# A change to a kernel

A Trainium2 kernel in Tile for eight cores. Each change is traced through the code before it is run; then its result is given, and at the end why.

## The inputs

From the reference program:

~~~python
kernel_name = 'mk_conv_preact_d1_conv_nchw256_40c0e1'
_drawn_inputs = setup_float32
def setup_float32(seed: int = 0):
    np.random.seed(seed)
    _w = jnp.asarray
    def _rec_inputs():
        import jax
        import jax.numpy as jnp
        _gk = jax.random.key(0)
        x = -0.0003929 + 0.9999 * jax.random.normal(jax.random.fold_in(_gk, 1), (4, 256, 256, 64), jnp.float32)
        return x
    x = _rec_inputs()
    def _L0_conv_setup():
        import jax, jax.numpy as jnp
        import numpy as np
        from jax import lax
        def _dct_mat(N):
            n = np.arange(N)
            k = np.arange(N)[:, None]
            return jnp.asarray(2.0 * np.cos(np.pi * (2 * n + 1) * k / (2 * N)), jnp.float32)
        def _idct_mat(N):
            n = np.arange(N)[:, None]
            k = np.arange(N)
            w = np.ones(N)
            w[0] = 0.5
            return jnp.asarray(w * np.cos(np.pi * (2 * n + 1) * k / (2 * N)) / N, jnp.float32)
        def _l2norm(x, eps=1e-12):
            n = jnp.sqrt(jnp.sum(x * x, axis=-1, keepdims=True))
            return x / jnp.maximum(n, eps)
        key = jax.random.key(0)
        ks = jax.random.split(key, 10)
        B, H, W, C = (4, 256, 256, 64)
        heads, dim_head = (4, 16)
        hd = heads * dim_head
        s = 0.05
        return {'x_input': jax.random.normal(ks[0], (B, H, W, C), jnp.float32), 'Wq': jax.random.normal(ks[1], (C, hd), jnp.float32) * s, 'Wk': jax.random.normal(ks[2], (C, hd), jnp.float32) * s, 'Wv': jax.random.normal(ks[3], (C, hd), jnp.float32) * s, 'rescale': jnp.ones((heads, 1, 1), jnp.float32), 'proj_w': jax.random.normal(ks[4], (hd, C), jnp.float32) * s, 'proj_b': jnp.zeros((C,), jnp.float32), 'c1a_w': jax.random.normal(ks[5], (C, C, 1, 1), jnp.float32) * s, 'c1b_w': jax.random.normal(ks[6], (C, 1, 3, 3), jnp.float32) * s, 'c2_w': jax.random.normal(ks[7], (C, C, 1, 1), jnp.float32) * s, 'coef_emb': jax.random.uniform(ks[8], (H, W), jnp.float32)}
    _L0_conv_all = _L0_conv_setup()
    _L0_conv_in = {k: v for k, v in _L0_conv_all.items() if k in ('Wq', 'Wk', 'Wv', 'rescale', 'proj_w', 'proj_b', 'c1a_w', 'c1b_w', 'c2_w', 'coef_emb', )}
    del _L0_conv_all
    return {
        "x": x,
        "L0_conv_Wq": _L0_conv_in["Wq"],
        "L0_conv_Wk": _L0_conv_in["Wk"],
        "L0_conv_Wv": _L0_conv_in["Wv"],
        "L0_conv_rescale": _L0_conv_in["rescale"],
        "L0_conv_proj_w": _L0_conv_in["proj_w"],
        "L0_conv_proj_b": _L0_conv_in["proj_b"],
        "L0_conv_c1a_w": _L0_conv_in["c1a_w"],
        "L0_conv_c1b_w": _L0_conv_in["c1b_w"],
        "L0_conv_c2_w": _L0_conv_in["c2_w"],
        "L0_conv_coef_emb": _L0_conv_in["coef_emb"],
    }
def setup_float32(seed=0):
    import zlib
    import numpy as np
    out = dict(_drawn_inputs(seed))
    spreads = {'L0_conv_rescale': (1.0, 0.6), 'L0_conv_proj_b': (0.0, 0.8)}
    factors = {'L0_conv_Wq': 8.0,
     'L0_conv_Wk': 8.0,
     'L0_conv_Wv': 6.187,
     'L0_conv_proj_w': 6.238,
     'L0_conv_c1a_w': 8.0,
     'L0_conv_c1b_w': 8.0}
    for name, (base, spread) in spreads.items():
        noise = np.random.default_rng([zlib.crc32(name.encode()), seed]).standard_normal(out[name].shape)
        drawn = base * np.exp(spread * noise) if base else spread * noise
        out[name] = jnp.asarray(drawn.astype(out[name].dtype))
    for name, factor in factors.items():
        out[name] = (out[name] * factor).astype(out[name].dtype)
    return out
def setup_inputs():
    return {k: jnp.asarray(v).astype(jnp.bfloat16) for k, v in setup_float32(0).items()}
~~~

## The kernel

This version passes the check below. Lines that stand in the diff are not repeated here, as marked.

~~~python
# ... lines 1 to 4 stand in the diff
import concourse.tile as tile
from concourse import mybir
from concourse.libnrt import PhysicalAddress
from concourse.replica_groups import get_dma_mask_from_physical, logical_to_physical_core_id
BF = mybir.dt.bfloat16
F32 = mybir.dt.float32
ACT = mybir.ActivationFunctionType
ALU = mybir.AluOpType
AX = mybir.AxisListType
POOL = mybir.EngineType.Pool
SP = mybir.EngineType.SP
H = W = 256
C = 64
R = 64
NP = 33
KB = 1024
def input_shard_spec():
    return {
        "x": ("core_a", None, None, None),
        "L0_conv_coef_emb": (("core_b", "hbm"), None),
    }
def _row_of():
    rows = np.zeros(R, np.int64)
    for q in range(4):
        for i in range(8):
            for j in range(2):
                rows[(q * 8 + i) * 2 + j] = q * 16 + j * 8 + i
    return rows
def _constants():
    n = np.arange(H)
    dct = 2.0 * np.cos(np.pi * (2 * n + 1) * n[:, None] / (2 * H))
    wgt = np.ones(H)
    wgt[0] = 0.5
    idct = wgt * np.cos(np.pi * (2 * n[:, None] + 1) * n / (2 * H)) / H
    rows = _row_of()
    mht = np.zeros((8, 128, 2, R + 2), np.float32)
    for core in range(8):
        g = core % 4
        ks = list(64 * g + rows) + [64 * g + 64, 64 * g - 1]
        for col, k in enumerate(ks):
            if 0 <= k < H:
                mht[core, :, :, col] = dct[k].reshape(2, 128).T
    mwt = dct.T.reshape(2, 128, W).transpose(1, 0, 2)
    iwt = idct.T.reshape(2, 128, W).transpose(1, 0, 2)
    iht = np.zeros((128, 2, H))
    for kt in range(2):
        for half in range(2):
            ks = 64 * (2 * kt + half) + rows
            iht[half * 64:half * 64 + 64, kt, :] = idct[:, ks].T
    bf = ml_dtypes.bfloat16
    grp = (np.arange(128)[:, None] // 8 == np.arange(128)[None, :] // 8).astype(np.float32)
    p = np.arange(128)
    mask = np.stack([(p // 16) % 2 == 0, (p // 16) % 2 == 1], 1).astype(np.float32)
    headsel = np.zeros((4, 128), np.float32)
    for q in range(128):
        headsel[(q % 64) // 16, q] = 1.0
    ident32 = (p[:, None] % 32 == np.arange(32)[None, :]).astype(np.float32)
    hmask = np.zeros((128, 2, 32), np.float32)
    for h2 in range(2):
        hmask[:, h2, h2 * 16:h2 * 16 + 16] = 1.0
    return dict(
        mht=mht, mwt=mwt.astype(bf), iwt=iwt.astype(bf), iht=iht.astype(bf),
        grpb=grp.astype(bf), grpf=grp, mask=mask, headsel=headsel.astype(bf),
        ident=np.eye(128).astype(bf), ident32=ident32, hmask=hmask.astype(bf),
    )
def kernel(tc: tile.TileContext, ins: dict, outs: list) -> None:
    nc = tc.nc
    V, S, G, T, Y = nc.vector, nc.scalar, nc.gpsimd, nc.tensor, nc.sync
# ... lines 73 to 80 stand in the diff
        tc.psum_pool(name="ps", bufs=4) as pp,
    ):
        def ps():
            return pp.tile([128, 1024], F32, name="ps", tag="ps")
# ... lines 85 to 90 stand in the diff
            t = cp.tile(shape, dt, name=name)
            (eng or S).dma_start(out=t[:], in_=src)
            return t
        grpb = load("grpb", [128, 128], BF, cst["grpb"][:])
        grpf = load("grpf", [128, 128], F32, cst["grpf"][:])
        mwt = load("mwt", [128, 2, W], BF, cst["mwt"][:])
        iwt = load("iwt", [128, 2, W], BF, cst["iwt"][:])
        iht = load("iht", [128, 2, H], BF, cst["iht"][:])
        mask = load("mask", [128, 2], F32, cst["mask"][:])
        headsel = load("headsel", [4, 128], BF, cst["headsel"][:])
        ident = load("ident", [128, 128], BF, cst["ident"][:])
        ident32 = load("ident32", [128, 32], F32, cst["ident32"][:])
        hmask = load("hmask", [128, 2, 32], BF, cst["hmask"][:])
        wqk = cp.tile([128, 128], BF, name="wqk")
        wv = cp.tile([128, 64], BF, name="wv")
        pw = cp.tile([128, 64], BF, name="pw")
        pb16 = cp.tile([128, 1], BF, name="pb16")
        wn = cp.tile([64, 2, 2, 64], BF, name="wn")
        wd16 = cp.tile([128, 2, 9], BF, name="wd16")
        resc = cp.tile([4, 1], BF, name="resc")
        for j in range(2):
            sl = slice(j * 64, j * 64 + 64)
            S.dma_start(out=wqk[sl, 0:64], in_=ins["L0_conv_Wq"][:])
            S.dma_start(out=wqk[sl, 64:128], in_=ins["L0_conv_Wk"][:])
            S.dma_start(out=wv[sl, :], in_=ins["L0_conv_Wv"][:])
            S.dma_start(out=pw[sl, :], in_=ins["L0_conv_proj_w"][:])
            S.dma_start(out=pb16[sl, :], in_=ins["L0_conv_proj_b"][:].rearrange("(c o) -> c o", o=1))
            S.dma_start(out=wn[:, 0, j, :], in_=ins["L0_conv_c1a_w"][:].rearrange("o i a b -> o (i a b)"))
            S.dma_start(out=wn[:, 1, j, :], in_=ins["L0_conv_c2_w"][:].rearrange("o i a b -> o (i a b)"))
        for q in range(4):
            S.dma_start(out=wd16[q * 32:q * 32 + 32], in_=ins["L0_conv_c1b_w"][:].rearrange("(u c) o a b -> c u (o a b)", u=2))
        S.dma_start(out=resc[:], in_=ins["L0_conv_rescale"][:].rearrange("h a b -> h (a b)"))
        pt = ps()
        T.matmul(pt[:, 0:64], wn[:, 0].rearrange("o j i -> o (j i)"), ident[0:64, 0:64], start=True, stop=True)
        T.matmul(pt[:, 64:128], wn[:, 1].rearrange("o j i -> o (j i)"), ident[0:64, 0:64], start=True, stop=True)
        T.matmul(pt[:, 128:129], headsel[:], resc[:], start=True, stop=True)
        c1aT = cp.tile([128, 64], BF, name="c1aT")
        c2T = cp.tile([128, 128], BF, name="c2T")
        V.tensor_copy(c1aT[:], pt[:, 0:64])
        V.memset(c2T[:], 0.0)
        V.tensor_copy(c2T[0:64, 0:64], pt[0:64, 64:128])
        V.tensor_copy(c2T[64:128, 64:128], pt[64:128, 64:128])
        rescp = cp.tile([128, 1], F32, name="rescp")
        V.tensor_copy(rescp[:], pt[:, 128:129])
        pb = cp.tile([128, 1], F32, name="pb")
        V.tensor_copy(pb[:], pb16[:])
        wdf = cp.tile([128, 2, 9], F32, name="wdf")
        V.tensor_copy(wdf[:], wd16[:])
        wd = cp.tile([128, 2, 9, 32], BF, name="wd")
        for u in range(2):
            for t in range(9):
                V.tensor_scalar(wd[:, u, t, :], ident32[:], wdf[:, u, t:t + 1], None, ALU.mult)
        p2 = cp.tile([128, 2, 64], BF, name="p2")
        for h2 in range(2):
# ... lines 145 to 202 stand in the diff
                for c0 in range(0, C, 14):
                    n = min(14, C - c0)
                    nb = 2
                    per = n // 2
                    pt = ps()
                    for ci in range(n):
# ... lines 209 to 219 stand in the diff
                n = min(4, NP - i0)
                pt = ps()
                for ii in range(n):
                    for wt in range(2):
                        T.matmul(pt[:, ii * 256:ii * 256 + 256], tt[:, wt, 2 * (i0 + ii):2 * (i0 + ii) + 2, :].rearrange("p r c -> p (r c)"), mwt[:, wt, :], start=(wt == 0), stop=(wt == 1))
                if n == 4:
                    S.activation(X[:, i0 // 8, :, i0 % 8:i0 % 8 + 4, :].rearrange("p b i k -> p i b k"),
                                 pt[:].rearrange("p (i b k) -> p i b k", i=4, b=32), ACT.Copy)
                else:
                    S.activation(Xe[:], pt[:, 0:256], ACT.Copy)
# ... lines 230 to 241 stand in the diff
                            cb = 2 * (t * 4 + k) + h
                            for j in range(2):
# ... lines 244 to 293 stand in the diff
            az = big("az", [128, 129, 32], BF, 145)
            G.memset(az[:, :, 0:16], 0.0)
            V.tensor_tensor(az[:, 0:128, 16:32], sf, bc_last(sume[:], 16), ALU.mult)
            Ht = big("Ht", [128, 2, 18, 258], BF, 0)
            G.memset(Ht[:, :, :, 0:1], 0.0)
            G.memset(Ht[:, :, :, 257:258], 0.0)
            for rp in range(4):
                for u in range(2):
                    pt = ps()
                    for q in range(4):
                        for j in range(2):
                            T.matmul(pt[q * 32:q * 32 + 32, j * 512:j * 512 + 512], c1aT[j * 64:j * 64 + 64, u * 32:u * 32 + 32],
                                     xrows(slice(j * 64, j * 64 + 64), q, 2 * rp, 2), start=True, stop=True,
                                     tile_position=(j * 64, q * 32))
                    for j in range(2):
                        S.activation(Ht[:, u, 1 + j * 8 + 2 * rp:3 + j * 8 + 2 * rp, 1:257],
                                     pt[:, j * 512:j * 512 + 512].rearrange("p (r w) -> p r w", r=2), ACT.Gelu)
            pt = ps()
            for q in range(4):
                for u in range(2):
                    top = X[64:128, q - 1, :, 7, :] if q > 0 else Xe[64:128, :]
                    bot = X[0:64, q + 1, :, 0, :] if q < 3 else Xe[0:64, :]
                    T.matmul(pt[q * 32:q * 32 + 32, u * 256:u * 256 + 256], c1aT[64:128, u * 32:u * 32 + 32], top,
                             start=True, stop=True, tile_position=(64, q * 32))
                    T.matmul(pt[q * 32:q * 32 + 32, 512 + u * 256:512 + u * 256 + 256], c1aT[0:64, u * 32:u * 32 + 32], bot,
                             start=True, stop=True, tile_position=(0, q * 32))
            S.activation(Ht[:, :, 0, 1:257], pt[:, 0:512].rearrange("p (u w) -> p u w", u=2), ACT.Gelu)
            S.activation(Ht[:, :, 17, 1:257], pt[:, 512:1024].rearrange("p (u w) -> p u w", u=2), ACT.Gelu)
            XH = big("XH", [128, 4, 8, W], BF, 97)
            XHq = XH[:].rearrange("p q i w -> p q (i w)")
            for rp in range(4):
                pts = [ps(), ps()]
                for tap in range(9):
                    dy, dx = tap // 3, tap % 3
                    for g in range(4):
                        for q in range(4):
                            cg = (g + q) % 4
                            j, u = cg // 2, cg % 2
                            r0 = j * 8 + 2 * rp + dy
                            T.matmul(pts[q // 2][cg * 32:cg * 32 + 32, (q % 2) * 512:(q % 2) * 512 + 512],
                                     wd[q * 32:q * 32 + 32, u, tap, :],
                                     Ht[q * 32:q * 32 + 32, u, r0:r0 + 2, dx:dx + 256],
                                     start=(tap == 0), stop=(tap == 8), tile_position=(q * 32, cg * 32))
                for qh in range(2):
                    h1b = big("h1b", [128, 2, 512], BF, 51, bufs=2)
                    xc = big("xc", [128, 2, 512], BF, 55, bufs=2)
                    h2t = big("h2t", [128, 2, 512], BF, 59, bufs=2)
                    S.activation(h1b[:].rearrange("p a b -> p (a b)"), pts[qh][:], ACT.Gelu)
                    sl = slice(2 * qh, 2 * qh + 2)
                    cl = slice(rp * 512, rp * 512 + 512)
                    for a in range(2):
                        V.tensor_tensor(xc[:, a].rearrange("p (i b k) -> p i b k", i=2, b=32),
                                        h1b[:, a].rearrange("p (i b k) -> p i b k", i=2, b=32),
                                        xrows(slice(0, 128), 2 * qh + a, 2 * rp, 2), ALU.add)
                    pt = ps()
# ... lines 349 to 355 stand in the diff
                    pt = ps()
                    for q in range(4):
                        for j in range(2):
                            T.matmul(pt[q * 32:q * 32 + 32, j * 512:j * 512 + 512], wv[j * 64:j * 64 + 64, hp * 32:hp * 32 + 32],
                                     xrows(slice(j * 64, j * 64 + 64), q, 2 * rp, 2), start=True, stop=True,
                                     tile_position=(j * 64, q * 32))
                    S.activation(Vt[:, hp, :, 2 * rp:2 * rp + 2, :].rearrange("p j r w -> p j (r w)"),
                                 pt[:].rearrange("p (j z) -> p j z", j=2), ACT.Copy)
            azf = az[:].rearrange("p a b -> p (a b)")
            zt = big("zt", [128, 2, 32, 128], BF, 64)
            coef4 = ins["L0_conv_coef_emb"]
            for kwt in range(2):
                us = []
                for oo in range(2):
                    o = kwt * 2 + oo
                    U = big("U", [128, 2, 2, 8, 64], BF, 129, bufs=2)
                    for j in range(2):
                        pt = ps()
                        for cbk in range(8):
                            cb = o * 8 + cbk
                            for h2 in range(2):
# ... lines 377 to 383 stand in the diff
                                                 tile_position=((j * 2 + hp) * 32, q * 32))
                        (V.tensor_copy if j == 0 else S.copy)(U[:, j].rearrange("p a b c -> p (a b c)"), pt[:])
                    us.append(U)
                for qh in range(2):
                    D = big("D", [128, 2, 8, 128], BF, 137, bufs=2)
                    cf = big("cf", [128, 2, 8, 128], BF, 185.5)
                    for j in range(2):
                        for qq in range(2):
                            r0 = (2 * qh + qq) * 16 + j * 8
                            Y.dma_start(out=cf[j * 64:j * 64 + 64, qq], in_=coef4[r0:r0 + 8, kwt * 128:kwt * 128 + 128].rearrange("(o r) w -> o r w", o=1).to_broadcast([64, 8, 128]))
                    for oo in range(2):
                        pt = ps()
                        for cbk in range(8):
                            cb = (kwt * 2 + oo) * 8 + cbk
                            for hp in range(2):
                                for qq in range(2):
                                    q = 2 * qh + qq
                                    for j in range(2):
                                        T.matmul(pt[j * 64:j * 64 + 64, qq * 512:qq * 512 + 512].rearrange("p (i w) -> p i w", i=8)[:, :, cbk * 8:cbk * 8 + 8],
                                                 us[oo][q * 32:q * 32 + 32, j, hp, cbk, :],
                                                 Vt[q * 32:q * 32 + 32, hp, j, :, cb * 8:cb * 8 + 8], start=(hp == 0), stop=(hp == 1),
                                                 tile_position=(q * 32, j * 64))
                        for qq in range(2):
                            w0 = kwt * 128 + oo * 64
                            V.scalar_tensor_tensor(D[:, qq, :, oo * 64:oo * 64 + 64], pt[:, qq * 512:qq * 512 + 512].rearrange("p (i w) -> p i w", i=8),
                                                   pb[:], XH[:, 2 * qh + qq, :, w0:w0 + 64], ALU.add, ALU.subtract)
# ... lines 410 to 416 stand in the diff
                            pi = i0 + ii
                            o = pt[:, ii * 128:ii * 128 + 128]
                            ws = slice(kwt * 128, kwt * 128 + 128)
                            T.matmul(o, XH[:, 2 * qh + pi // 8, pi % 8, ws], ident[:], start=True, stop=False)
                            T.matmul(o, D[:, pi // 8, pi % 8, :], ident[:], start=False, stop=True)
                        S.copy(zt[:, kwt, qh * 16 + i0:qh * 16 + i0 + 8, :].rearrange("p a b -> p (a b)"), pt[:])
            yt = big("yt", [128, 4, 64, 32], BF, 113)
            zr = zt[:].rearrange("p t a (j c) -> p t c (a j)", j=2)
            for c0 in range(0, 32, 4):
                pt = ps()
                for ci in range(4):
                    for kwt in range(2):
                        for s in range(2):
                            T.matmul(pt[s * 64:s * 64 + 64, ci * 256:ci * 256 + 256], zr[:, kwt, s * 32 + c0 + ci, :], iwt[:, kwt, :],
                                     start=(kwt == 0), stop=(kwt == 1))
                dst = yt[:, :, :, c0:c0 + 4].rearrange("p g n c -> p c (g n)")
                if (c0 // 4) % 2:
                    V.tensor_copy(dst, pt[:].rearrange("p (c n) -> p c n", c=4))
# ... lines 435 to 476 stand in the diff
                        if r == 0:
                            got = 0
                            for s in range(1, 8):
# ... lines 480 to 497 stand in the diff
            return a
        def bc_last(ap, n):
            sh = list(ap.shape)
            names = "abcd"[:len(sh) - 1]
# ... lines 502 to 508 stand in the diff
~~~

## The check

Each version is built for the chip and then run in the instruction-level simulator with its race detector on. The run must end, and the outputs must be finite and agree with the reference within bounds. A version can fail by a data race, a semaphore race, a deadlock, NaN or inf, wrong values, a read of memory that it has not written, or a refusal by the build. The simulator fills memory that was never written with NaN and refuses most reads of bytes that still belong to an earlier tile. Tile gives a tile its slot at its first write; tiles of one tag take their slots in the order in which the code first writes them, while other ready work may be reordered; a deadlock over slots is found when the kernel is built.

## Change 1, to the kernel above

~~~diff
--- before.py
+++ after.py
@@ -1,4 +1,3 @@
-import math
 import ml_dtypes
 import numpy as np
 import concourse.bass as bass
@@ -73,8 +72,7 @@
     x_d = ins["x"]
     out_d = outs[0]
     cst = {k: nc.inline_tensor(np.ascontiguousarray(v), name="cst_" + k) for k, v in _constants().items()}
-    gath = nc.dram_tensor("gath", [2, 7, 4, 128, 2, 16 * C], BF)
-    eps_ln = 16.0 * math.log(2.0)
+    gath = nc.dram_tensor("gath", [2, 7, 4, 128, 32 * C], BF)
     with (
         tc.sbuf_pool(name="const", bufs=1) as cp,
         tc.sbuf_pool(name="big", bufs=1) as bp,
@@ -85,6 +83,12 @@
         def big(name, shape, dt, off, bufs=1):
             return bp.tile(shape, dt, name=name, tag=name, offset=int(off * KB), bufs=bufs)
         pid_s = Y.partition_id()
+        pid_a = S.partition_id()
+        xq = big("xq", [128, W * C], BF, 97)
+        for k in range(4):
+            for b in range(2):
+                Y.dma_start(out=xq[b * 64:b * 64 + 64, k * 4096:k * 4096 + 4096],
+                            in_=x_d[b][bass.ds((pid_s % 4) * 64, 64), k * 64:k * 64 + 64, :].rearrange("p w c -> p (w c)"))
         mht = cp.tile([128, 2, R + 2], F32, name="mht")
         Y.dma_start(out=mht[:], in_=cst["mht"][bass.ds(pid_s, 1)].rearrange("o p t k -> p (o t) k"))
         def load(name, shape, dt, src, eng=None):
@@ -145,58 +149,80 @@
             V.tensor_scalar(p2[:, h2, :], pw[:], mask[:, h2:h2 + 1], None, ALU.mult)
         ones1 = cp.tile([128, 1], BF, name="ones1")
         V.memset(ones1[:], 1.0)
-        def phase(p):
+        def load_x(p):
             x = big("x", [128, 2, W * C], BF, 0)
             xv = x_d[p].rearrange("(t p) w c -> p t (w c)", p=128)
             for k in range(8):
                 t, cc = k % 2, k // 2
                 Y.dma_start(out=x[:, t, cc * 4096:cc * 4096 + 4096], in_=xv[:, t, cc * 4096:cc * 4096 + 4096])
-            ND = 14
-            st6 = cp.tile([128, 2, ND, 6], F32, name="st6")
-            aacc = cp.tile([128, 2, 3], F32, name="aacc")
-            sums = cp.tile([128, 2, 2], F32, name="sums")
-            mv = cp.tile([128, 2, 2], F32, name="mv")
-            junk = big("junk", [128, 3072], BF, 64)
-            sm = cp.tile([128, 2, 8], F32, name="sm")
-            mhr = cp.tile([128, 2, R + 2], BF, name="mhr")
-            mhf = cp.tile([128, 2, R + 2], F32, name="mhf")
-            mbc = cp.tile([128, 2, 128], F32, name="mbc")
-            for t in range(2):
-                for k in range(ND):
-                    V.bn_stats(st6[:, t, k, :], x[:, t, k * 512:k * 512 + 512])
-                gp = ps()
-                for k in range(18):
-                    o = ND * 512 + k * 512
-                    T.matmul(gp[:, 0:512], grpb[:], x[:, t, o:o + 512], start=(k == 0), stop=(k == 17))
-                for k in range(3):
-                    o = ND * 512 + k * 3072
-                    S.activation(junk[:], x[:, t, o:o + 3072], ACT.Square, accum_out=aacc[:, t, k:k + 1])
-                V.bn_aggr(mv[:, t, :], st6[:, t].rearrange("p a b -> p (a b)"))
-                nd = float(ND * 512)
-                V.tensor_scalar(sums[:, t, 0:1], mv[:, t, 0:1], nd, None, ALU.mult)
-                V.tensor_tensor(sm[:, t, 0:1], mv[:, t, 0:1], mv[:, t, 0:1], ALU.mult)
-                V.tensor_tensor(sm[:, t, 0:1], sm[:, t, 0:1], mv[:, t, 1:2], ALU.add)
-                V.tensor_reduce(sm[:, t, 1:2], aacc[:, t, :], AX.X, ALU.add)
-                V.scalar_tensor_tensor(sums[:, t, 1:2], sm[:, t, 0:1], nd, sm[:, t, 1:2], ALU.mult, ALU.add)
-                V.tensor_reduce(sm[:, t, 2:3], gp[:, 0:512], AX.X, ALU.add)
-                gq = ps()
-                T.matmul(gq[:, 0:2], grpf[:], sums[:, t, :], start=True, stop=True)
-                inv = 1.0 / (8 * W * C)
-                V.tensor_tensor(sm[:, t, 3:4], gq[:, 0:1], sm[:, t, 2:3], ALU.add)
-                V.tensor_scalar(sm[:, t, 3:4], sm[:, t, 3:4], inv, None, ALU.mult)
-                V.tensor_tensor(sm[:, t, 4:5], sm[:, t, 3:4], sm[:, t, 3:4], ALU.mult)
-                V.scalar_tensor_tensor(sm[:, t, 5:6], gq[:, 1:2], inv, sm[:, t, 4:5], ALU.mult, ALU.subtract)
-                V.tensor_scalar(sm[:, t, 5:6], sm[:, t, 5:6], 0.0, 1e-5, ALU.max, ALU.add)
-            S.activation(sm[:, :, 6], sm[:, :, 5], ACT.Ln)
-            S.activation(sm[:, :, 7], sm[:, :, 6], ACT.Exp, scale=-0.5)
+            return x
+        x_first = load_x(0)
+        st6 = cp.tile([128, 16, 6], F32, name="st6")
+        aacc = cp.tile([128, 4], F32, name="aacc")
+        sums = cp.tile([128, 2], F32, name="sums")
+        mv = cp.tile([128, 2], F32, name="mv")
+        sm = cp.tile([128, 8], F32, name="sm")
+        ms = cp.tile([128, 2], F32, name="ms")
+        rx = cp.tile([128, 2, 2, 2], F32, name="rx")
+        junk = big("junk", [128, 2048], BF, 129)
+        gp = ps()
+        for k in range(4):
+            for m in range(4):
+                o = k * 4096 + m * 512
+                V.bn_stats(st6[:, k * 4 + m, :], xq[:, o:o + 512])
+                T.matmul(gp[:, 0:512], grpb[:], xq[:, o + 2048:o + 2560], start=(k + m == 0), stop=(k + m == 6))
+            S.activation(junk[:], xq[:, k * 4096 + 2048:k * 4096 + 4096], ACT.Square, accum_out=aacc[:, k:k + 1])
+        V.bn_aggr(mv[:], st6[:].rearrange("p a b -> p (a b)"))
+        nd = 16.0 * 512
+        V.tensor_scalar(sums[:, 0:1], mv[:, 0:1], nd, None, ALU.mult)
+        V.tensor_tensor(sm[:, 0:1], mv[:, 0:1], mv[:, 0:1], ALU.mult)
+        V.tensor_tensor(sm[:, 0:1], sm[:, 0:1], mv[:, 1:2], ALU.add)
+        V.tensor_reduce(sm[:, 1:2], aacc[:], AX.X, ALU.add)
+        V.scalar_tensor_tensor(sums[:, 1:2], sm[:, 0:1], nd, sm[:, 1:2], ALU.mult, ALU.add)
+        V.tensor_reduce(sm[:, 2:3], gp[:, 0:512], AX.X, ALU.add)
+        gq = ps()
+        T.matmul(gq[:, 0:2], grpf[:], sums[:], start=True, stop=True)
+        inv = 1.0 / (8 * W * C)
+        V.tensor_tensor(sm[:, 3:4], gq[:, 0:1], sm[:, 2:3], ALU.add)
+        V.tensor_scalar(ms[:, 0:1], sm[:, 3:4], inv, None, ALU.mult)
+        V.tensor_tensor(sm[:, 4:5], ms[:, 0:1], ms[:, 0:1], ALU.mult)
+        V.scalar_tensor_tensor(sm[:, 5:6], gq[:, 1:2], inv, sm[:, 4:5], ALU.mult, ALU.subtract)
+        V.tensor_scalar(sm[:, 5:6], sm[:, 5:6], 0.0, 1e-5, ALU.max, ALU.add)
+        G.tensor_scalar(ms[:, 1:2], sm[:, 5:6], -0.5, None, ALU.pow)
+        def peers(arm):
+            r = arm.logical % 8
+            g = r % 4
+            base = arm.logical - r
+            for gd in range(4):
+                dphys = logical_to_physical_core_id(base + (r - g) + gd, arm.node_id_4)
+                pa = PhysicalAddress.from_phys(dphys, node_id=arm.node_id_4)
+                m = 0xFFFF if gd == g else get_dma_mask_from_physical(int(arm) % 128, dphys)
+                bits = [b for b in range(16) if m >> b & 1]
+                halves = [sum(1 << b for b in bits[h::2]) for h in range(2)]
+                yield g, gd, pa, halves, len(bits)
+        with tc.collective(replica_groups=[list(range(8))], shared_outs=[rx[:]], sems=1, alternate_barrier_sems=True) as cc:
+            for arm in tc.SwitchCoreId([POOL]):
+                got = 0
+                for g, gd, pa, halves, n in peers(arm):
+                    for b in range(2):
+                        cc.remote_dma(rx[(g % 2) * 64:(g % 2) * 64 + 64, g // 2, b, :], ms[b * 64:b * 64 + 64, :],
+                                      remote_sem=cc.sems[0], pid=pa.pnc, routing_id=pa.rid, dma_engine_mask=halves[b])
+                    got += n
+                cc.wait_inc(cc.sems[0], got, acquire=[rx[:]])
+        mhr = cp.tile([128, 2, 2, R + 2], BF, name="mhr")
+        mhf = cp.tile([128, 2, R + 2], F32, name="mhf")
+        mbc = cp.tile([128, 2, 128], F32, name="mbc")
+        dl = cp.tile([128, 2, R + 2], F32, name="dl")
+        for p in range(2):
             dps = ps()
             for t in range(2):
-                V.tensor_scalar(mhr[:, t, :], mht[:, t, :], sm[:, t, 7:8], None, ALU.mult)
-                V.tensor_copy(mhf[:, t, :], mhr[:, t, :])
-                V.tensor_copy(mbc[:, t, :], sm[:, t, 3:4].to_broadcast([128, 128]))
+                V.tensor_scalar(mhr[:, p, t, :], mht[:, t, :], rx[:, t, p, 1:2], None, ALU.mult)
+                V.tensor_copy(mhf[:, t, :], mhr[:, p, t, :])
+                V.tensor_copy(mbc[:, t, :], rx[:, t, p, 0:1].to_broadcast([128, 128]))
                 T.matmul(dps[:, 0:R + 2], mbc[:, t, :], mhf[:, t, :], start=(t == 0), stop=(t == 1))
-            dl = cp.tile([128, R + 2], F32, name="dl")
-            V.tensor_copy(dl[:], dps[:, 0:R + 2])
+            V.tensor_copy(dl[:, p], dps[:, 0:R + 2])
+        def phase(p):
+            x = x_first if p == 0 else load_x(p)
             tt = big("tt", [128, 2, R + 2, C], BF, 64)
             xs = x[:].rearrange("p t (w c) -> p t w c", c=C)
             for wt in range(2):
@@ -209,11 +235,11 @@
                         b, ix = ci // per, ci % per
                         o = b * 512 + ix * (R + 2)
                         for t in range(2):
-                            T.matmul(pt[:, o:o + R + 2], xs[:, t, wt * 128:wt * 128 + 128, c0 + ci], mhr[:, t, :], start=(t == 0), stop=(t == 1))
+                            T.matmul(pt[:, o:o + R + 2], xs[:, t, wt * 128:wt * 128 + 128, c0 + ci], mhr[:, p, t, :], start=(t == 0), stop=(t == 1))
                     src = pt[:].rearrange("p (b z) -> p b z", b=2)[:, :, 0:per * (R + 2)].rearrange("p b (i k) -> p b i k", i=per)
                     for b in range(2):
                         dst = tt[:, wt, :, c0 + b * per:c0 + b * per + per].rearrange("p k c -> p c k")
-                        V.tensor_tensor(dst, src[:, b], dl[:].rearrange("p (o k) -> p o k", o=1).to_broadcast([128, per, R + 2]), ALU.subtract)
+                        V.tensor_tensor(dst, src[:, b], dl[:, p].rearrange("p (o k) -> p o k", o=1).to_broadcast([128, per, R + 2]), ALU.subtract)
             X = big("X", [128, 4, 32, 8, 8], BF, 80.5)
             Xe = big("Xe", [128, W], BF, 96.5)
             for i0 in range(0, NP, 4):
@@ -230,12 +256,21 @@
             def xrows(ph, q, i, n):
                 v = X[ph, q, :, i:i + n, :]
                 return v.rearrange("p b i k -> p i b k")
-            s1 = big("s1", [128, 4, 2, 256], F32, 34.5)
-            nsb = big("nsb", [128, 4, 2, 272], F32, 42.5)
-            for q in range(4):
+            s1 = big("s1", [128, 8, 2, 128], F32, 34.5)
+            rk = big("rk", [128, 8, 2, 136], F32, 42.5)
+            mx = cp.tile([128, 8, 16], F32, name="mx")
+            sume = cp.tile([128, 128], F32, name="sume")
+            qkzs = []
+            for m in range(3):
+                qkz = big("qkz%d" % m, [128, 2, 4, 4, 64], BF, 18.5 + 4 * m)
+                G.memset(qkz[:, :, :, 0:2, 16:48], 0.0)
+                qkzs.append(qkz)
+            for qt in range(8):
+                q = qt // 2
                 spt = ps()
-                npt = ps()
-                for t in range(4):
+                for t2 in range(2):
+                    t = (qt % 2) * 2 + t2
+                    qkz = qkzs[(qt * 2 + t2) % 3]
                     pt = ps()
                     for k in range(4):
                         for h in range(2):
@@ -244,50 +279,43 @@
                                 T.matmul(pt[h * 64:h * 64 + 64, j * 512 + k * 128:j * 512 + k * 128 + 128],
                                          X[j * 64:j * 64 + 64, q, cb].rearrange("p i k -> p (i k)"),
                                          wqk[j * 64:j * 64 + 64, :], start=True, stop=True)
-                    qkz = big("qkz", [128, 2, 4, 4, 64], BF, 18.5, bufs=3)
-                    if p == 0 and q == 0 and t < 3 or True:
-                        G.memset(qkz[:, :, :, 0:2, 16:48], 0.0)
-                    qd = qkz[:].rearrange("p j k a b -> p (j k a) b")
                     qv = bass_gap(qkz)
                     S.activation(qv, pt[:].rearrange("p (a h d) -> p a h d", h=2, d=16), ACT.Copy)
                     sq = big("sq", [128, 8, 128], BF, 30.5, bufs=2)
                     V.tensor_tensor(sq[:].rearrange("p a (b h d) -> p (a b) h d", h=2, d=16), qv, qv, ALU.mult)
-                    for j in range(2):
-                        for hp in range(2):
-                            for h in range(2):
-                                o = slice((j * 2 + hp) * 32, (j * 2 + hp) * 32 + 32)
-                                hs = slice(h * 64, h * 64 + 64)
-                                for k in range(4):
-                                    blk = t * 4 + k
-                                    for h2 in range(2):
-                                        T.matmul(spt[o, h * 512 + blk * 16:h * 512 + blk * 16 + 16],
-                                                 qkz[hs, j, k, hp, h2 * 32:h2 * 32 + 32],
-                                                 qkz[hs, j, k, 2 + hp, h2 * 48:h2 * 48 + 16], start=(h2 == 0), stop=(h2 == 1),
-                                                 tile_position=(h * 64, (j * 2 + hp) * 32))
-                                    T.matmul(npt[o, h * 512 + 256 + blk:h * 512 + 257 + blk],
-                                             sq[hs, j * 4 + k, hp * 32:hp * 32 + 32], ones1[hs, :], start=True, stop=True,
-                                             tile_position=(h * 64, (j * 2 + hp) * 32))
-                                for h2 in range(2):
-                                    T.matmul(npt[o, h * 512 + t * 64:h * 512 + t * 64 + 64],
-                                             hmask[hs, h2, :],
-                                             sq[hs, j * 4:j * 4 + 4, 64 + hp * 32 + h2 * 16:64 + hp * 32 + h2 * 16 + 16],
-                                             start=(h2 == 0), stop=(h2 == 1), tile_position=(h * 64, (j * 2 + hp) * 32))
-                V.tensor_scalar(s1[:, q], spt[:].rearrange("p (h z) -> p h z", h=2)[:, :, 0:256], rescp[:], None, ALU.mult)
-                V.tensor_scalar(nsb[:, q], npt[:].rearrange("p (h z) -> p h z", h=2)[:, :, 0:272], 1e-24, None, ALU.max)
-            nf = nsb[:].rearrange("p a b c -> p (a b) c")
-            S.activation(nf, nf, ACT.Ln, scale=65536.0)
-            lk = nf[:, :, 0:256].rearrange("p a (k e) -> p a k e", e=16)
-            lq = nf[:, :, 256:272]
-            s1v = s1[:].rearrange("p a b (k e) -> p (a b) k e", e=16)
-            for a in range(8):
-                G.tensor_tensor(lk[:, a], lk[:, a], bc_last(lq[:, a], 16), ALU.add)
-            S.activation(nf[:, :, 0:256], nf[:, :, 0:256], ACT.Exp, scale=-0.5, bias=lnb[:])
-            V.tensor_tensor(s1v, s1v, lk, ALU.mult)
+                    tiles = [(j, hp, h, slice((j * 2 + hp) * 32, (j * 2 + hp) * 32 + 32), slice(h * 64, h * 64 + 64))
+                             for j in range(2) for hp in range(2) for h in range(2)]
+                    for k in range(4):
+                        blk = t2 * 4 + k
+                        for h2 in range(2):
+                            for j, hp, h, o, hs in tiles:
+                                T.matmul(spt[o, h * 512 + blk * 16:h * 512 + blk * 16 + 16],
+                                         qkz[hs, j, k, hp, h2 * 32:h2 * 32 + 32],
+                                         qkz[hs, j, k, 2 + hp, h2 * 48:h2 * 48 + 16], start=(h2 == 0), stop=(h2 == 1),
+                                         tile_position=(h * 64, (j * 2 + hp) * 32))
+                    for k in range(4):
+                        blk = t2 * 4 + k
+                        for j, hp, h, o, hs in tiles:
+                            T.matmul(spt[o, h * 512 + 256 + blk:h * 512 + 257 + blk],
+                                     sq[hs, j * 4 + k, hp * 32:hp * 32 + 32], ones1[hs, :], start=True, stop=True,
+                                     tile_position=(h * 64, (j * 2 + hp) * 32))
+                    for h2 in range(2):
+                        for j, hp, h, o, hs in tiles:
+                            T.matmul(spt[o, h * 512 + 128 + t2 * 64:h * 512 + 192 + t2 * 64],
+                                     hmask[hs, h2, :],
+                                     sq[hs, j * 4:j * 4 + 4, 64 + hp * 32 + h2 * 16:64 + hp * 32 + h2 * 16 + 16],
+                                     start=(h2 == 0), stop=(h2 == 1), tile_position=(h * 64, (j * 2 + hp) * 32))
+                sv = spt[:].rearrange("p (h z) -> p h z", h=2)
+                V.tensor_scalar(rk[:, qt], sv[:, :, 128:264], 1e-24, None, ALU.max)
+                G.tensor_scalar(rk[:, qt], rk[:, qt], -0.5, None, ALU.pow)
+                V.scalar_tensor_tensor(s1[:, qt], sv[:, :, 0:128], rescp[:], rk[:, qt, :, 0:128], ALU.mult, ALU.mult)
+                sf = s1[:, qt].rearrange("p h (k e) -> p (h k) e", e=16)
+                for h in range(2):
+                    sh = s1[:, qt, h].rearrange("p (k e) -> p k e", e=16)
+                    G.tensor_tensor(sh, sh, bc_last(rk[:, qt, h, 128:136], 16), ALU.mult)
+                V.tensor_reduce(mx[:, qt], sf, AX.X, ALU.max)
+                G.tensor_tensor(sf, sf, bc_last(mx[:, qt], 16), ALU.subtract)
             sf = s1[:].rearrange("p a b (k e) -> p (a b k) e", e=16)
-            mx = cp.tile([128, 128], F32, name="mx")
-            sume = cp.tile([128, 128], F32, name="sume")
-            V.tensor_reduce(mx[:], sf, AX.X, ALU.max)
-            V.tensor_tensor(sf, sf, bc_last(mx[:], 16), ALU.subtract)
             S.activation(sf, sf, ACT.Exp)
             V.tensor_reduce(sume[:], sf, AX.X, ALU.add)
             V.reciprocal(sume[:], sume[:])
@@ -349,7 +377,7 @@
                     for a in range(2):
                         T.matmul(pt[:, a * 512:a * 512 + 512], c2T[:], xc[:, a, :], start=True, stop=True)
                     S.activation(h2t[:].rearrange("p a b -> p (a b)"), pt[:], ACT.Gelu)
-                    V.tensor_tensor(XHq[:, sl, cl], h2t[:], xc[:], ALU.add)
+                    G.tensor_tensor(XHq[:, sl, cl], h2t[:], xc[:], ALU.add)
             Vt = big("Vt", [128, 2, 2, 8, W], BF, 113)
             for rp in range(4):
                 for hp in range(2):
@@ -377,7 +405,7 @@
                                 for q in range(4):
                                     for hp in range(2):
                                         g = slice((j * 2 + hp) * 32, (j * 2 + hp) * 32 + 32)
-                                        bix = (q * 2 + cb % 2) * 16 + cb // 2
+                                        bix = ((q * 2 + cb // 16) * 2 + cb % 2) * 8 + (cb // 2) % 8
                                         off = bix * 32 + (16 if h2 == 0 else 0)
                                         T.matmul(pt[q * 32:q * 32 + 32, hp * 512 + cbk * 64:hp * 512 + cbk * 64 + 64],
                                                  azf[g, off:off + 32], p2[g, h2, :], start=(h2 == 0), stop=(h2 == 1),
@@ -410,7 +438,7 @@
                     V.tensor_tensor(D[:], D[:], cf[:], ALU.mult)
                     for qq in range(2):
                         dv = D[:, qq].rearrange("p i (b k) -> p i b k", k=8)
-                        V.tensor_tensor(dv, dv, X[:, 2 * qh + qq, kwt * 16:kwt * 16 + 16].rearrange("p b i k -> p i b k"), ALU.add)
+                        G.tensor_tensor(dv, dv, X[:, 2 * qh + qq, kwt * 16:kwt * 16 + 16].rearrange("p b i k -> p i b k"), ALU.add)
                     for i0 in range(0, 16, 8):
                         pt = ps()
                         for ii in range(8):
@@ -435,42 +463,33 @@
                 else:
                     S.copy(dst, pt[:].rearrange("p (c n) -> p c n", c=4))
             yin = big("yin", [128, 2, 2, 64 * 32], BF, 153.5)
-            with tc.collective(replica_groups=[list(range(8))], shared_outs=[yin[:], gath[:]], sems=5, alternate_barrier_sems=True) as cc:
+            with tc.collective(replica_groups=[list(range(8))], shared_outs=[yin[:], gath[p]], sems=5, alternate_barrier_sems=True) as cc:
                 for arm in tc.SwitchCoreId([POOL]):
-                    r = arm.logical % 8
-                    base = arm.logical - r
-                    g = r % 4
                     got = 0
-                    for gd in range(4):
-                        dphys = logical_to_physical_core_id(base + (r - g) + gd, arm.node_id_4)
-                        pa = PhysicalAddress.from_phys(dphys, node_id=arm.node_id_4)
-                        if gd == g:
-                            m = 0xFFFF
-                        else:
-                            m = get_dma_mask_from_physical(int(arm) % 128, dphys)
-                        bits = [b for b in range(16) if m >> b & 1]
+                    for g, gd, pa, halves, n in peers(arm):
                         for c2 in range(2):
-                            mm = sum(1 << b for b in bits[c2::2])
                             cc.remote_dma(yin[(g % 2) * 64:(g % 2) * 64 + 64, g // 2, c2, :],
                                           yt[c2 * 64:c2 * 64 + 64, gd].rearrange("p n c -> p (n c)"),
-                                          remote_sem=cc.sems[0], pid=pa.pnc, routing_id=pa.rid, dma_engine_mask=mm)
-                        got += len(bits)
+                                          remote_sem=cc.sems[0], pid=pa.pnc, routing_id=pa.rid, dma_engine_mask=halves[c2])
+                        got += n
                     cc.wait_inc(cc.sems[0], got, acquire=[yin[:]])
-                pid = nc.partition_id()
                 for k in range(4):
-                    xr = big("xr", [128, 2, 16, C], BF, 177.5)
-                    Y.dma_start(out=xr[:], in_=x_d[p][:, bass.ds((pid % 4) * 64 + k * 16, 16), :].rearrange("(t p) w c -> p t w c", p=128))
-                    ot = big("ot", [128, 2, 16, C], BF, 169.5, bufs=2)
-                    for nt in range(2):
+                    nt, hf = k // 2, k % 2
+                    xr = big("xr", [128, 32, C], BF, 177.5, bufs=2)
+                    S.dma_start(out=xr[:], in_=x_d[p][nt * 128:nt * 128 + 128, bass.ds((pid_a % 4) * 64 + hf * 32, 32), :])
+                    ot = big("ot", [128, 32, C], BF, 169.5, bufs=2)
+                    for m in range(2):
                         pt = ps()
                         for c2 in range(2):
                             for kt in range(2):
+                                o = (hf * 2 + m) * 512
                                 T.matmul(pt[:, c2 * 512:c2 * 512 + 512], iht[:, kt, nt * 128:nt * 128 + 128],
-                                         yin[:, kt, c2, k * 512:k * 512 + 512], start=(kt == 0), stop=(kt == 1))
-                        V.tensor_tensor(ot[:, nt].rearrange("p n (s c) -> p s n c", s=2), pt[:].rearrange("p (s n c) -> p s n c", s=2, n=16),
-                                        xr[:, nt].rearrange("p n (s c) -> p s n c", s=2), ALU.add)
-                    Y.dma_start(out=out_d[p][:, k * 16:k * 16 + 16, :].rearrange("(t p) w c -> p t w c", p=128), in_=ot[:])
-                    for arm in tc.SwitchCoreId([POOL]):
+                                         yin[:, kt, c2, o:o + 512], start=(kt == 0), stop=(kt == 1))
+                        ms_ = slice(m * 16, m * 16 + 16)
+                        V.tensor_tensor(ot[:, ms_].rearrange("p n (s c) -> p s n c", s=2), pt[:].rearrange("p (s n c) -> p s n c", s=2, n=16),
+                                        xr[:, ms_].rearrange("p n (s c) -> p s n c", s=2), ALU.add)
+                    Y.dma_start(out=out_d[p][nt * 128:nt * 128 + 128, hf * 32:hf * 32 + 32, :], in_=ot[:])
+                    for arm in tc.SwitchCoreId([POOL, SP]):
                         r = arm.logical % 8
                         base = arm.logical - r
                         dphys = logical_to_physical_core_id(base, arm.node_id_4)
@@ -480,18 +499,15 @@
                                 m = get_dma_mask_from_physical(logical_to_physical_core_id(base + s, arm.node_id_4), dphys)
                                 got += bin(m).count("1")
                             cc.wait_inc(cc.sems[1 + k], got, acquire=[gath[p, :, k]])
+                            for s in range(1, 8):
+                                b = 2 * (s // 4) + p
+                                w0 = 64 * (s % 4) + 32 * hf
+                                Y.dma_start(out=out_d[b][nt * 128:nt * 128 + 128, w0:w0 + 32, :].rearrange("p w c -> p (w c)"), in_=gath[p, s - 1, k])
                         else:
                             pa = PhysicalAddress.from_phys(dphys, node_id=arm.node_id_4)
                             m = get_dma_mask_from_physical(int(arm) % 128, dphys)
-                            cc.remote_dma(gath[p, r - 1, k].rearrange("p t n -> p (t n)"), ot[:].rearrange("p t n c -> p (t n c)"),
+                            cc.remote_dma(gath[p, r - 1, k], ot[:].rearrange("p n c -> p (n c)"),
                                           remote_sem=cc.sems[1 + k], pid=pa.pnc, routing_id=pa.rid, dma_engine_mask=m)
-            with tc.If(pid == 0):
-                for k in range(4):
-                    for r in range(1, 8):
-                        b = 2 * (r // 4) + p
-                        w0 = 64 * (r % 4) + 16 * k
-                        for t in range(2):
-                            Y.dma_start(out=out_d[b][t * 128:t * 128 + 128, w0:w0 + 16, :].rearrange("p w c -> p (w c)"), in_=gath[p, r - 1, k, :, t, :])
         def bass_gap(qkz):
             v = qkz[:].rearrange("p j k a b -> p (j k a) b")
             a = v[:, :, 0:64].rearrange("p a (x y) -> p a x y", y=16)[:, :, 0:4:3, :]
@@ -502,7 +518,5 @@
             pat = "p " + " ".join(names) + " -> p " + " ".join(names[:-1]) + (" (%s o)" % names[-1])
             v = ap.rearrange("p (a o) -> p a o", o=1) if len(sh) == 2 else ap
             return v.to_broadcast(sh + [n])
-        lnb = cp.tile([128, 1], F32, name="lnb")
-        V.memset(lnb[:], eps_ln)
         for p in range(2):
             phase(p)
~~~

### Trace

1. The hunks, in order:
 - Import and header: `math` and `eps_ln` go; `gath` becomes [2, 7, 4, 128, 32*C].
 - Start: `pid_a`; `xq` at 97 KB with eight Y loads.
 - Statistics: `x` loads move to `load_x`; one pass over `xq` replaces the per-phase pass. New are `ms`, `rx`, `junk` at 129 KB, a G `pow`, `peers` and a first collective with one semaphore.
 - `mhr` and `dl` gain an index `p`.
 - Attention: `s1`, `rk`, three `qkz` tiles, `spt` holding scores and norms, reordered matmuls, `mx` per `qt`.
 - Two adds move from V to G; `bix` changes.
 - Tail: `peers` reused, `xr`/`ot` reshaped, `xr` with two slots, S loads, the gather's output DMAs inside `SwitchCoreId([POOL, SP])`; `lnb` goes.

2. Names. Do `math`, `eps_ln`, `lnb`, `pid` or `nsb` survive anywhere? The only uses were the `Ln`/`Exp` path, the `tc.If(pid == 0)` block and the old xr load, all removed. `bass_gap` and `bc_last` are defined below the statistics, but only `phase` calls them, and `phase` runs last. Closed.

3. Fixed offsets.
 - `xq`: 16384*2 B = 32 KB, 97 to 129. `junk`: 4 KB, 129 to 133. `x` holds 0 to 64, so all three coexist.
 - `qkz0..2`: 2*4*4*64*2 = 4096 B each, 18.5 to 30.5. `sq`: two of 2 KB, to 34.5. `s1`: 8 KB, to 42.5. `rk`: 8*2*136*4 = 8704 B, 8.5 KB, to 51, where `h1b` starts.
 - `ot`: two of 4 KB, 169.5 to 177.5. `xr`: two of 4 KB, to 185.5, exactly where `cf` starts.
 - `XH` (97 to 129) and `U` (129) reuse the `xq` and `junk` bytes; the readers of `xq` all end in the statistics, which feed `mhr`, on which `tt` and `X` depend. No overlap of live data, and no cycle.
 - The const pool gains about 0.2 KB net, since `st6` shrinks from 672 to 384 B while `mhr` and `dl` double. Small.

4. Statistics coverage. For k=0, m=0, `bn_stats` takes columns 0:512 and the matmul 2048:2560; for k=3, m=3 they take 13824:14336 and 15872:16384. The `Square` takes the second 2048 columns of each k. So each half covers 8192 values, equal to `nd = 16.0 * 512`, and both make 16384 = W*C. `start=(k + m == 0)` is true only at the first, and `stop=(k + m == 6)` only at k=m=3. `gp` has only this one group open. Correct.

5. Group layout. Partition b*64+row of `xq` is row (g*64+row) of batch b; the 8-partition blocks of `grpb` never straddle partition 64. `ms[:,0]` is the mean; `ms[:,1]` is (var+eps)^-0.5. Can G take that operand? `sm` and `ms` are SBUF fp32, so PSUM is not touched; the variance is clamped to 0 and 1e-5 added, so the base is positive. The Trainium skill does not say which engines have `pow`, so a refusal of that op remains a small risk.

6. The exchange. Sender g writes `rx[(g % 2) * 64:..., g // 2, b, :]` from `ms[b * 64:...]`. Row g*64+i is t=g//2, partition (g%2)*64+i, the layout of `mht`. Four g and two b cover all 128x2x2 pairs, so `rx` holds no unwritten element once all have landed. Does the wait count them all? Each sender's two masks split `bits`, total n; the receiver sums n over its four peers, using the mask from itself to each. For gd=g it is 16. That is the arithmetic `yin` used before, with the same two calls per peer. `acquire=[rx[:]]` then orders the V reads of `rx`.

7. Three collectives now alternate barrier semaphores instead of two. Can the third meet a leftover of the first? Each collective's barrier spans all eight cores, and a core reaches the third only through the second's barrier, which every core enters after its first one. Adjacent ones use different semaphores. No unordered increment is visible in the printed lines.

8. `mhr[:, p, t, :]` and `dl[:, p]` are written for p=0 and 1 before `phase(0)`; the reads use the same `p`. `mhf` and `mbc` are rewritten for p=1 as tracked tiles, so the earlier matmuls are waited on. `x_first` is loaded once, and phase 1 calls `load_x(1)`. Closed.

9. `qkz` is cleared once per phase and then reused as (qt*2+t2)%3: 0,1,2,0,... to 15%3=0. Does the evacuation destroy the zeros? `[:, :, 0:4:3, :]` addresses 0:16 and 48:64 only; the gap 16:48 stays. The reads of q at h2=0 take 0:32 and at h2=1 take 32:64, data plus gap. Preserved, and rewrites wait for the previous readers.

10. PSUM groups in `spt`. Could one group's start clear another's bits? Zero regions are bank x quadrant, per the Trainium skill's PSUM page. For fixed k, h2=0 runs eight tiles: quadrant j*2+hp (four) by bank h (two), all different; then h2=1 finishes them before k+1 starts. The `hmask` loop has the same order with its k columns inside one matmul, and the `ones1` matmuls are single. Finished columns keep their data, since only bits are cleared. No partial sum is lost.

11. Row tiles. That page warns that different row tiles must not write one bank at the same time. Row position h*64 always goes with bank h, so each bank has one row tile; four column tiles there are in different quadrants. Safe.

12. Columns read. Scores fill blk*16 for blk 0..7, 0:128; k norms 128:192 and 192:256; q norms 256:264. V reads 128:264 and 0:128 on all 128 partitions, all written. Four slots of two banks hold `spt` plus rotating `pt`; `pt` frees itself by the S copy, so the slots do not lock.

13. Normalization: `rk` is max(n,1e-24)^-0.5, at most 1e12 in fp32, finite. `s1` is score*rescale*rk_k, then G multiplies `rk[:, qt, h, 128:136]` broadcast over 16, giving the cosine scaled. All G operands are SBUF. `mx[:, qt]` is [128,16], matching (h k). Exponents are at most 0.

14. `bix`: `s1` flattens as (qt*2+h)*8+blk, with qt=2q+t//2. For cb=21: h=1, cb//2=10, t=2, k=2, so t//2=1, blk=2. The new form gives (((2q+1)*2+1)*8)+2, the same. At cb=31, q=3: 127, and az 128 supplies the trailing zeros. Correct.

15. The moved adds: `XHq`, `h2t`, `xc`, `D`, `X` are all SBUF, with the V instruction's shapes; GpSimd avoids PSUM. Legal.

16. Tail. k=0..3 gives nt=k//2, hf=k%2. For k=3, m=1: o=1536, n 48..63 of the core's 64 columns; `ot` rows 16..31 of hf=1. `xr` takes the same 32 columns. The remote send is 2048 values per partition into `gath[p, r - 1, k]`, and arm 0 writes b=2*(s//4)+p, w0=64*(s%4)+32*hf; s=7 gives b=2+p, w0=192+32*hf. All columns are covered once, core 0's own in its `out_d[p]` store.

17. The gather DMA on Y reads `gath` after `wait_inc` on POOL. What orders it across engines? `acquire=[gath[p, :, k]]` makes the wait the writer of those bytes, and Tile adds the semaphore, with SP now listed in the switch. Different `p` use different `gath[p]`, so phase 1 overwrites nothing being read. Other cores' sends do not wait on core 0's Y queue except at the next barrier, so no cycle.

18. Weighing: indices, banks, counts and spaces all close. The riskiest new access is the Y read of `gath` inside the arm, closed by `cc.wait_inc(cc.sems[1 + k], got, acquire=[gath[p, :, k]])`. Remaining doubt is the build's view of `pow` on G and of the two-engine switch. A pass is the forecast.

Verdict before the run: it passes the check (chance of passing: 77 in 100).

### Result

The version was refused by the build.

~~~text
AssertionError: tensor_scalar on nc.gpsimd: op0=pow and op1=bypass must each be one of bypass, add, subtract, mult, max, min, is_equal, is_gt, is_ge, is_le, is_lt, the Pool engine's TENSOR_SCALAR op set (neuron-cc: NCC_IXCG966 "Instruction engine check failed (Pool)"; a bit-vector op pair is a Vector-engine-only form there, NCC_IBIR766). not_equal and the bit-vector ops run on nc.vector.tensor_scalar; divide, pow, mod and abs_max on neither engine's tensor_scalar
~~~

## Why change 1 failed

Another version passed the same check. Against the failing version (the hunks that bear on the fault; one other is left out):

~~~diff
--- before.py
+++ after.py
@@ -1,3 +1,4 @@
+import math
 import ml_dtypes
 import numpy as np
 import concourse.bass as bass
@@ -73,6 +74,7 @@
     out_d = outs[0]
     cst = {k: nc.inline_tensor(np.ascontiguousarray(v), name="cst_" + k) for k, v in _constants().items()}
     gath = nc.dram_tensor("gath", [2, 7, 4, 128, 32 * C], BF)
+    eps_ln = 16.0 * math.log(2.0)
     with (
         tc.sbuf_pool(name="const", bufs=1) as cp,
         tc.sbuf_pool(name="big", bufs=1) as bp,
@@ -188,7 +190,8 @@
         V.tensor_tensor(sm[:, 4:5], ms[:, 0:1], ms[:, 0:1], ALU.mult)
         V.scalar_tensor_tensor(sm[:, 5:6], gq[:, 1:2], inv, sm[:, 4:5], ALU.mult, ALU.subtract)
         V.tensor_scalar(sm[:, 5:6], sm[:, 5:6], 0.0, 1e-5, ALU.max, ALU.add)
-        G.tensor_scalar(ms[:, 1:2], sm[:, 5:6], -0.5, None, ALU.pow)
+        S.activation(sm[:, 6:7], sm[:, 5:6], ACT.Ln)
+        S.activation(ms[:, 1:2], sm[:, 6:7], ACT.Exp, scale=-0.5)
         def peers(arm):
             r = arm.logical % 8
             g = r % 4
@@ -307,15 +310,18 @@
                                      start=(h2 == 0), stop=(h2 == 1), tile_position=(h * 64, (j * 2 + hp) * 32))
                 sv = spt[:].rearrange("p (h z) -> p h z", h=2)
                 V.tensor_scalar(rk[:, qt], sv[:, :, 128:264], 1e-24, None, ALU.max)
-                G.tensor_scalar(rk[:, qt], rk[:, qt], -0.5, None, ALU.pow)
-                V.scalar_tensor_tensor(s1[:, qt], sv[:, :, 0:128], rescp[:], rk[:, qt, :, 0:128], ALU.mult, ALU.mult)
-                sf = s1[:, qt].rearrange("p h (k e) -> p (h k) e", e=16)
-                for h in range(2):
-                    sh = s1[:, qt, h].rearrange("p (k e) -> p k e", e=16)
-                    G.tensor_tensor(sh, sh, bc_last(rk[:, qt, h, 128:136], 16), ALU.mult)
-                V.tensor_reduce(mx[:, qt], sf, AX.X, ALU.max)
-                G.tensor_tensor(sf, sf, bc_last(mx[:, qt], 16), ALU.subtract)
+                V.tensor_scalar(s1[:, qt], sv[:, :, 0:128], rescp[:], None, ALU.mult)
+            rf = rk[:].rearrange("p a b c -> p (a b) c")
+            S.activation(rf, rf, ACT.Ln, scale=65536.0)
+            for a in range(16):
+                lk = rf[:, a, 0:128].rearrange("p (k e) -> p k e", e=16)
+                (G if a % 2 else V).tensor_tensor(lk, lk, bc_last(rf[:, a, 128:136], 16), ALU.add)
+            S.activation(rf[:, :, 0:128], rf[:, :, 0:128], ACT.Exp, scale=-0.5, bias=lnb[:])
+            sa = s1[:].rearrange("p a b c -> p (a b) c")
+            V.tensor_tensor(sa, sa, rf[:, :, 0:128], ALU.mult)
             sf = s1[:].rearrange("p a b (k e) -> p (a b k) e", e=16)
+            V.tensor_reduce(mx[:], sf, AX.X, ALU.max)
+            V.tensor_tensor(sf, sf, bc_last(mx[:], 16), ALU.subtract)
             S.activation(sf, sf, ACT.Exp)
             V.tensor_reduce(sume[:], sf, AX.X, ALU.add)
             V.reciprocal(sume[:], sume[:])
@@ -518,5 +524,7 @@
             pat = "p " + " ".join(names) + " -> p " + " ".join(names[:-1]) + (" (%s o)" % names[-1])
             v = ap.rearrange("p (a o) -> p a o", o=1) if len(sh) == 2 else ap
             return v.to_broadcast(sh + [n])
+        lnb = cp.tile([128, 1], F32, name="lnb")
+        V.memset(lnb[:], eps_ln)
         for p in range(2):
             phase(p)
~~~

The message rejects a `tensor_scalar` on `nc.gpsimd` with `op0=pow` and `op1=bypass`. The first such line traced is `G.tensor_scalar(ms[:, 1:2], sm[:, 5:6], -0.5, None, ALU.pow)`, where `None` is the second scalar and no second op is given, which the message shows as bypass. A second one stands in the attention loop: `G.tensor_scalar(rk[:, qt], rk[:, qt], -0.5, None, ALU.pow)`. Both carry the same op pair. The message does not name the line; the first is the likely one, since it is called before `phase` runs.

The rule comes from the message: the Pool engine's op set for this instruction is bypass, add, subtract, mult, max, min and five comparisons. It adds that `pow` runs on neither engine's `tensor_scalar`, so moving the line to V would not help.

The repair removes both lines. It computes x^-0.5 on S as `ACT.Ln` followed by `ACT.Exp` with `scale=-0.5`, the form the passing kernel used. For `rk`, the `scale=65536.0` on the norms is undone by `bias=lnb[:]`, with `eps_ln = 16.0 * math.log(2.0)`: two logs of 65536 are added and halved, which is 16 ln 2. `lnb`, `eps_ln` and `import math` return for that. This cures the cause: no `pow` is left in the printed code.

On a chip. The build refuses this version, so no program exists and nothing reaches a chip.

The trace in hindsight. Step 5 met the line. It asked whether G can take the operand, checked memory, dtype and a positive base, and left "a small risk". Step 13 then took the second `pow` as computed values without asking about the op, and step 18 forecast a pass with that doubt open.

What was assumed is that an ALU enum member is accepted by each engine's `tensor_scalar`. The printed code gave a warning: the removed code reached the same power through `ACT.Ln` and `ACT.Exp` on S, with the extra `lnb` bias, and no retained printed line uses `pow`. That was reason for suspicion, though the exact op set is given by the message.

Step 3's total for the const pool holds: `mhr` and `dl` gain 264 B each, `st6` loses 288 B, and the other small tiles leave about 0.2 KB. Its range for `XH` is wrong: 4*8*256*2 B is 16 KB, so `XH` ends at 113, and `Vt` and later `yt` take 113 to 129. Step 17 reaches the right order by a wrong picture: `wait_inc` as printed runs nothing on POOL; it declares the count, and the Y reads of the acquired bytes of `gath` wait for that count. None of this bears on the result. No second fault was named.

To carry over. When a change moves arithmetic to GpSimd with `tensor_scalar`, check each op of the pair against the Pool op set that the message lists, besides memory and dtype; `pow` is in neither engine's `tensor_scalar` set.
